# A change to a kernel

A Trainium2 kernel in Tile for eight cores. Each change is traced through the code before it is run; then its result is given, and at the end why.

## The inputs

From the reference program:

~~~python
kernel_name = 'mk_vit_tower_cls_d1_tok_img512_r4_3752cc'
~~~

The reference program's inputs, by name, type and shape, before any split over the cores:

~~~text
x: bfloat16 [64, 2, 104, 104]
cls_tok: bfloat16 [1, 1, 128]
L0_tok_gamma: bfloat16 [10, 104, 104]
L0_tok_beta: bfloat16 [10, 104, 104]
L0_tok_W: bfloat16 [128, 10, 8, 8]
L0_tok_b: bfloat16 [128]
L0_attn_Wq: bfloat16 [64, 128]
L0_attn_Wk: bfloat16 [64, 128]
L0_attn_Wv: bfloat16 [128, 128]
L0_attn_Wgk1: bfloat16 [16, 128]
L0_attn_Wgk2: bfloat16 [64, 16]
L0_attn_bgk2: bfloat16 [64]
L0_attn_gnorm_w: bfloat16 [32]
L0_attn_Wg: bfloat16 [128, 128]
L0_attn_Wo: bfloat16 [128, 128]
L0_ffn_router_w: bfloat16 [128, 8]
L0_ffn_w1: bfloat16 [8, 128, 512]
L0_ffn_b1: bfloat16 [8, 512]
L0_ffn_w2: bfloat16 [8, 512, 128]
L0_ffn_b2: bfloat16 [8, 128]
L0_ffn_gamma: bfloat16 [8, 128]
L0_ffn_beta: bfloat16 [8, 128]
~~~

## The kernel

This version passes the check below.

~~~python
import concourse.bass as bass
from concourse import mybir
from contextlib import ExitStack
BF = mybir.dt.bfloat16
F32 = mybir.dt.float32
U32 = mybir.dt.uint32
AF = mybir.ActivationFunctionType
OP = mybir.AluOpType
AX = mybir.AxisListType
NB = 8
T = 170
CHUNKS = ((0, 1, 2), (4, 5, 6), (3, 7))
NCH = len(CHUNKS)
CM = 3 * T
HC = 85
NPIX = 10 * 104 * 104
ALLAX = ("core_a", "core_b", "hbm")
def input_shard_spec():
    return {"x": (ALLAX, None, None, None)}
def kernel(tc, ins, outs):
    nc = tc.nc
    out = outs[0]
    with ExitStack() as st:
        cpool = st.enter_context(tc.sbuf_pool(name="const", bufs=1))
        wpool = st.enter_context(tc.sbuf_pool(name="work", bufs=2))
        pp = st.enter_context(tc.psum_pool(name="pp", bufs=2))
        def ctile(shape, dt, name):
            return cpool.tile(shape, dt, name=name)
        def ts(o, i, s1, s2, o0, o1=OP.bypass):
            nc.vector.tensor_scalar(o, i, s1, s2, o0, o1)
        ET = mybir.EngineType
        prologue = ExitStack()
        prologue.enter_context(tc.manual_schedule(engines={ET.PE, ET.Activation, ET.DVE, ET.Pool, ET.SP}))
        nc.scalar.preload_act_table_set("natural_log_exp_and_others")
        x = ins["x"]
        xt = ctile([104, 104, 104], BF, "xt")
        nc.vector.memset(xt[0:40, 0, :], 0.0)
        nc.vector.memset(xt[64:104, 103, :], 0.0)
        wtok = ctile([128, 640], BF, "wtok")
        nc.scalar.dma_start(out=wtok[:], in_=ins["L0_tok_W"].rearrange("e c i j -> e (c i j)"))
        gmk = ctile([104, 26, 104], BF, "gmk")
        gam = wpool.tile([104, 26, 104], BF, name="gam", tag="A")
        def dma_gb(eng, t, p0, nm, g):
            eng.dma_start(out=t[p0 + 8 * g:p0 + 8 * g + 8], in_=ins[nm][2 * g:2 * g + 2].rearrange("c (q i) w -> i (c q) w", i=8))
        xfl = x.rearrange("b c h w -> (b c h w)")
        shifts = [(0, 0), (4, -4), (4, 4), (-4, -4), (-4, 4)]
        def dma_x(bh):
            for g, (dr, dw) in enumerate(shifts):
                p0 = 64 * bh + 8 * g
                qa = 1 if (dr < 0 and bh == 0) else 0
                qb = 103 if (dr > 0 and bh == 1) else 104
                base = (bh * 104 + qa) * 832 + dr * 104 + dw
                nc.sync.dma_start(out=xt[p0:p0 + 8, qa:qb, :], in_=xfl[base:base + (qb - qa) * 832].rearrange("(q i w) -> i q w", i=8, w=104))
                wd, ws = max(0, -dw), max(0, dw)
                if qa:
                    nc.sync.dma_start(out=xt[p0 + 4:p0 + 8, 0, wd:wd + 100], in_=x[0, 0, 0:4, ws:ws + 100])
                if qb == 103:
                    nc.sync.dma_start(out=xt[p0:p0 + 4, 103, wd:wd + 100], in_=x[NB - 1, 1, 100:104, ws:ws + 100])
        for g in range(5):
            dma_gb(nc.scalar if g % 2 else nc.sync, gmk, 0, "L0_tok_gamma", g)
        xs = wpool.tile([128, 13, 104], BF, name="xs", tag="hid", bufs=2)
        nc.scalar.dma_start(out=xs[:], in_=x.rearrange("b c (k r) w -> (b c k) r w", r=13))
        dma_x(0)
        for g in range(5):
            dma_gb(nc.sync, gam, 0, "L0_tok_gamma", g)
        for g in range(5):
            dma_gb(nc.sync, gam, 64, "L0_tok_beta", g)
        for g in range(5):
            dma_gb(nc.sync, gmk, 64, "L0_tok_gamma", g)
        dma_x(1)
        ident = ctile([128, 128], BF, "ident")
        nc.gpsimd.memset(ident[:], 0.0)
        nc.gpsimd.affine_select(out=ident[:], in_=ident[:], pattern=[[-1, 128]], compare_op=OP.not_equal, fill=1.0, base=0, channel_multiplier=1)
        pi = ctile([128, 1], U32, "pi")
        nc.gpsimd.iota(pi[:], pattern=[[0, 1]], base=0, channel_multiplier=1)
        wc = wpool.tile([128, 8, 2, 104], BF, name="wc", tag="hid", bufs=2)
        nc.gpsimd.memset(wc[:, :, :, 40:64], 0.0)
        def ldw(name, shape, src, eng=nc.gpsimd):
            t = ctile(shape, BF, name)
            eng.dma_start(out=t[:], in_=src)
            return t
        tokb = ldw("tokb", [128, 1], ins["L0_tok_b"].rearrange("(e a) -> e a", a=1))
        cls = ldw("cls", [128, 1], ins["cls_tok"].rearrange("a b e -> e (a b)"))
        wgk1 = ldw("wgk1", [16, 128], ins["L0_attn_Wgk1"][:, :])
        wgk2 = ldw("wgk2", [64, 16], ins["L0_attn_Wgk2"][:, :])
        wq = ldw("wq", [64, 128], ins["L0_attn_Wq"][:, :])
        wk = ldw("wk", [64, 128], ins["L0_attn_Wk"][:, :])
        wv = ldw("wv", [128, 128], ins["L0_attn_Wv"][:, :])
        wg = ldw("wg", [128, 128], ins["L0_attn_Wg"][:, :])
        wo = ldw("wo", [128, 128], ins["L0_attn_Wo"][:, :])
        bgk = ldw("bgk", [64, 1], ins["L0_attn_bgk2"].rearrange("(e a) -> e a", a=1))
        gnw = ldw("gnw", [32, 1], ins["L0_attn_gnorm_w"].rearrange("(e a) -> e a", a=1))
        oh = ctile([128, NB], F32, "oh")
        nc.gpsimd.memset(oh[:], 1.0)
        nc.gpsimd.affine_select(out=oh[:], in_=oh[:], pattern=[[-16, NB]], compare_op=OP.is_ge, fill=0.0, base=0, channel_multiplier=1)
        nc.gpsimd.affine_select(out=oh[:], in_=oh[:], pattern=[[16, NB]], compare_op=OP.is_ge, fill=0.0, base=15, channel_multiplier=-1)
        onesn = ctile([128, 128], F32, "onesn")
        nc.gpsimd.memset(onesn[:], 1.0 / NPIX)
        cen = ctile([128, 128], BF, "cen")
        nc.gpsimd.memset(cen[:], -1.0 / 128)
        nc.gpsimd.affine_select(out=cen[:], in_=cen[:], pattern=[[-1, 128]], compare_op=OP.not_equal, fill=127.0 / 128, base=0, channel_multiplier=1)
        jm = ctile([128, 128], BF, "jm")
        nc.gpsimd.memset(jm[:], 1.0 / 128)
        padw = {}
        for nm in ("wqT", "wkT", "wgkT"):
            padw[nm] = ctile([128, 4, 32], BF, nm)
            nc.gpsimd.memset(padw[nm][:], 0.0)
        rst = ctile([128, CM], BF, "rst")
        nc.gpsimd.memset(rst[:], 1.0)
        nc.gpsimd.memset(rst[:].rearrange("p (c t) -> p c t", t=HC)[:, :, 0:1], 0.0)
        gbx = ctile([128, 2, 128], BF, "gbx")
        nc.vector.memset(gbx[:].bitcast(U32), 0)
        w2 = ctile([128, 32, 128], BF, "w2")
        w1 = ctile([128, 8, 512], BF, "w1")
        bb = ctile([40, 128], BF, "bb")
        nc.sync.dma_start(out=bb[0:32], in_=ins["L0_ffn_b1"].rearrange("e (k f) -> (e k) f", f=128))
        nc.sync.dma_start(out=bb[32:40], in_=ins["L0_ffn_b2"][:, :])
        w2d = ins["L0_ffn_w2"].rearrange("e (k f) d -> f (e k) d", f=128)
        w1d = ins["L0_ffn_w1"].rearrange("e d f -> d e f")
        for i in range(2):
            nc.sync.dma_start(out=w2[:, 16 * i:16 * i + 16], in_=w2d[:, 16 * i:16 * i + 16])
            nc.sync.dma_start(out=w1[:, 4 * i:4 * i + 4], in_=w1d[:, 4 * i:4 * i + 4])
        rw = ldw("rw", [128, 8], ins["L0_ffn_router_w"][:, :], nc.sync)
        for g in range(4):
            for i_, nm in enumerate(("L0_ffn_gamma", "L0_ffn_beta")):
                nc.sync.dma_start(out=gbx[32 * g:32 * g + 2, i_], in_=ins[nm].rearrange("(k g) d -> k g d", g=4)[:, g])
        eps = {}
        for v in (1e-7, 1e-5, 1e-6):
            eps[v] = ctile([128, 1], F32, "eps%d" % len(eps))
            nc.vector.memset(eps[v][:], v)
        onec = ctile([128, 1], F32, "onec")
        nc.vector.memset(onec[:], 1.0)
        wre = wtok[:].rearrange("e (g c i j) -> e c j g i", g=5, c=2, j=8)
        for c in range(2):
            for o in (0, 64):
                dst = wc[:, :, c, o:o + 40].rearrange("e j (g i) -> e j g i", g=5)
                if c:
                    nc.vector.tensor_copy(dst, wre[:, c])
                else:
                    nc.scalar.copy(dst, wre[:, c])
        gi = ctile([128, 3], U32, "gi")
        ts(gi[:, 0:1], pi[:], 3, 7, OP.logical_shift_right, OP.bitwise_and)
        ts(gi[:, 1:2], pi[:], 7, None, OP.bitwise_and)
        ts(gi[:, 2:3], pi[:], 31, None, OP.bitwise_and)
        gf = ctile([128, 3], F32, "gf")
        nc.vector.tensor_copy(gf[:], gi[:])
        pm = ctile([128, 8], F32, "pm")
        gc, ic = gf[:, 0:1], gf[:, 1:2]
        ts(pm[:, 4:5], gc, 1.0, None, OP.is_equal)
        nc.vector.scalar_tensor_tensor(pm[:, 0:1], gc, 3.0, pm[:, 4:5], OP.is_equal, OP.add)
        ts(pm[:, 5:6], gc, 2.0, None, OP.is_equal)
        nc.vector.scalar_tensor_tensor(pm[:, 1:2], gc, 4.0, pm[:, 5:6], OP.is_equal, OP.add)
        ts(pm[:, 6:7], ic, 4.0, None, OP.is_lt)
        nc.vector.scalar_tensor_tensor(pm[:, 2:3], gc, 3.0, pm[:, 6:7], OP.is_ge, OP.mult)
        nc.vector.tensor_tensor(pm[:, 4:5], pm[:, 4:5], pm[:, 5:6], OP.add)
        nc.vector.scalar_tensor_tensor(pm[:, 3:4], ic, 4.0, pm[:, 4:5], OP.is_ge, OP.mult)
        keep = ctile([128, 4], F32, "keep")
        ts(keep[:], pm[:, 0:4], -1.0, 1.0, OP.mult, OP.add)
        gmv = gmk[:].rearrange("p (c q) w -> p c q w", c=2)
        def edges(o):
            sl_ = slice(o, o + 40)
            for k_, v_ in ((0, gmk[sl_, :, 0:4]), (1, gmk[sl_, :, 100:104]), (2, gmv[sl_, :, 0, :]), (3, gmv[sl_, :, 12, :])):
                ts(v_, v_, keep[(0 if o == 0 else 64):o + 40, k_:k_ + 1], None, OP.mult)
        aw = ctile([128, 13], F32, "aw")
        nc.vector.memset(aw[:], 2.0)
        em = ctile([128, 4], F32, "em")
        ts(em[:, 0:1], ic, 0.0, None, OP.is_equal)
        ts(em[:, 1:2], ic, 7.0, None, OP.is_equal)
        ts(em[:, 2:3], gf[:, 2:3], 0.0, None, OP.is_equal)
        ts(em[:, 3:4], gf[:, 2:3], 1.0, None, OP.is_equal)
        ts(aw[:, 0:4], aw[:, 0:4], em[:, 0:1], None, OP.subtract)
        ts(aw[:, 9:13], aw[:, 9:13], em[:, 1:2], None, OP.subtract)
        edges(0)
        xq = wpool.tile([128, 13, 104], F32, name="xq", tag="z")
        nc.scalar.activation(xq[:], xs[:], AF.Square)
        wT = ctile([104, 8, 2, 128], BF, "wT")
        for half in range(2):
            p = pp.tile([104, 8, 128], BF, name="pwt", tag="a%d" % half)
            for k in range(8):
                nc.tensor.transpose(p[:, k], wc[:, 4 * half + k // 2, k % 2], ident[:])
            dst = wT[:, 4 * half:4 * half + 4].rearrange("p j c e -> p (j c) e")
            if half:
                nc.vector.tensor_copy(dst, p[:])
            else:
                nc.scalar.copy(dst, p[:])
        zt = xt[:].rearrange("p (b r) w -> p b r w", b=4)
        def zmul(eng, bh, bl):
            sl = slice(64 * bh, 64 * bh + 40)
            return eng.tensor_tensor(zt[sl, bl], zt[sl, bl], gmk[sl], OP.mult)
        for bl in range(3):
            zmul(nc.vector, 0, bl)
        R = ctile([128, 2, 13], F32, "R")
        E = ctile([128, 2, 2, 13], F32, "E")
        for s, src in enumerate((xs, xq)):
            nc.vector.tensor_reduce(R[:, s], src[:], AX.X, OP.add)
            for q, o in enumerate((0, 100)):
                nc.vector.tensor_reduce(E[:, q, s], src[:, :, o:o + 4], AX.X, OP.add)
        nc.vector.tensor_tensor(E[:, 0], E[:, 0], E[:, 1], OP.add)
        nc.vector.scalar_tensor_tensor(E[:, 0], R[:], 2.0, E[:, 0], OP.mult, OP.subtract)
        nc.vector.tensor_tensor(E[:, 0], E[:, 0], aw[:].unsqueeze(1).broadcast_to([128, 2, 13]), OP.mult)
        nc.vector.tensor_tensor(R[:], R[:], E[:, 0], OP.add)
        V = ctile([128, 2], F32, "V")
        nc.vector.tensor_reduce(V[:], R[:], AX.X, OP.add)
        Vb = ctile([128, 2, NB], F32, "Vb")
        nc.vector.tensor_tensor(Vb[:], oh[:].unsqueeze(1).broadcast_to([128, 2, NB]), V[:].unsqueeze(2).broadcast_to([128, 2, NB]), OP.mult)
        zv = zt.rearrange("p b (c q) (x j) -> p b c q x j", c=2, j=8)
        def tokens(ch, res):
            imgs = CHUNKS[ch]
            ni = len(imgs)
            pz = res["pz"]
            h = wpool.tile([128, ni, T], BF, name="h", tag="h")
            nc.gpsimd.tensor_copy(h[:, :, 0:1], cls[:].unsqueeze(1).broadcast_to([128, ni, 1]))
            t1 = wpool.tile([128, ni, 169], F32, name="t1", tag="t1", bufs=1)
            for q, b in enumerate(imgs):
                nc.vector.scalar_tensor_tensor(t1[:, q], Gs[:], nmr[:, b:b + 1], Bs[:], OP.mult, OP.add)
            for q, b in enumerate(imgs):
                nc.vector.scalar_tensor_tensor(h[:, q, 1:T], pz[q], trs[:, b:b + 1], t1[:, q], OP.mult, OP.add)
            res["h"] = h
            return h
        def conv(ch, res, tg):
            imgs = CHUNKS[ch]
            if len({b // 4 for b in imgs}) == 1:
                pz = pp.tile([128, len(imgs), 169], F32, name="pz", tag=tg)
                res["pz"] = [pz[:, q] for q in range(len(imgs))]
                order = [(q, j) for q in range(len(imgs)) for j in range(8)]
            else:
                res["pz"] = [pp.tile([128, 169], F32, name="pz%d" % q, tag=tg)[:] for q in range(len(imgs))]
                order = [(q, j) for j in range(8) for q in range(len(imgs))]
            for k, (q, j) in enumerate(order):
                bh, bl = imgs[q] // 4, imgs[q] % 4
                for c in range(2):
                    nc.tensor.matmul(res["pz"][q], lhsT=wT[64 * bh:64 * bh + 40, j, c, :],
                                     rhs=zv[64 * bh:64 * bh + 40, bl, c, :, :, j], start=(j + c == 0), stop=(j + c == 8),
                                     skip_group_check=True)
                if k % 4 == 3:
                    yield
        res = [{} for _ in CHUNKS]
        conv0 = conv(0, res[0], "a0")
        for _ in range(2):
            next(conv0)
        pG = pp.tile([128, 13, 13], F32, name="pG", tag="m", bufs=4)
        pB = pp.tile([128, 13, 13], F32, name="pB", tag="m", bufs=4)
        for j in range(8):
            for c in range(2):
                for p_, o in ((pG, 0), (pB, 64)):
                    gbv = gam[:].rearrange("p (c q) (x j) -> p c q x j", c=2, j=8)
                    nc.tensor.matmul(p_[:], lhsT=wT[o:o + 40, j, c, :], rhs=gbv[o:o + 40, c, :, :, j], start=(j + c == 0), stop=(j + c == 8))
        Gs = ctile([128, 169], F32, "Gs")
        nc.scalar.copy(Gs[:], pG[:].rearrange("p a b -> p (a b)"))
        tokbf = ctile([128, 1], F32, "tokbf")
        nc.scalar.copy(tokbf[:], tokb[:])
        Bs = ctile([128, 169], F32, "Bs")
        nc.scalar.activation(Bs[:], pB[:].rearrange("p a b -> p (a b)"), AF.Identity, bias=tokbf[:])
        for _ in range(3):
            next(conv0)
        pst = pp.tile([128, 2, NB], F32, name="pst", tag="m", bufs=4)
        nc.tensor.matmul(pst[:].rearrange("p s b -> p (s b)"), lhsT=onesn[:], rhs=Vb[:].rearrange("p s b -> p (s b)"), start=True, stop=True)
        for _ in conv0:
            pass
        edges(64)
        zmul(nc.gpsimd, 1, 2)
        mom = ctile([128, 2, NB], F32, "mom")
        nc.vector.tensor_copy(mom[:], pst[:])
        tv = ctile([128, NB], F32, "tv")
        nc.vector.tensor_tensor(tv[:], mom[:, 0], mom[:, 0], OP.mult)
        nc.vector.tensor_tensor(tv[:], mom[:, 1], tv[:], OP.subtract)
        trs = ctile([128, NB], F32, "trs")
        nc.scalar.activation(trs[:], tv[:], AF.Ln, bias=eps[1e-7][:])
        nc.scalar.activation(trs[:], trs[:], AF.Exp, scale=-0.5)
        nmr = ctile([128, NB], F32, "nmr")
        nc.vector.scalar_tensor_tensor(nmr[:], mom[:, 0], -1.0, trs[:], OP.mult, OP.mult)
        def tr(src, rows):
            cols = src.free_size()
            p = pp.tile([128, 128], BF, name="trp", tag="m", bufs=4)
            nc.tensor.transpose(p[:cols, :rows], src, ident[:rows, :rows])
            return p[:cols, :rows]
        def padT(src, name, scale):
            t = padw[name]
            ts(t[:, :, 0:16], tr(src, 64).rearrange("e (h k) -> e h k", h=4), scale, None, OP.mult)
            return t[:].rearrange("e h k -> e (h k)")
        wgk2T = ctile([16, 64], BF, "wgk2T")
        nc.vector.tensor_copy(wgk2T[:], tr(wgk2[:], 64))
        p = pp.tile([128, 64], F32, name="pgk", tag="m", bufs=4)
        nc.tensor.matmul(p[:], lhsT=wgk1[:], rhs=wgk2T[:], start=True, stop=True)
        nc.vector.tensor_copy(padw["wgkT"][:, :, 0:16], p[:].rearrange("e (h k) -> e h k", h=4))
        wgkTf = padw["wgkT"][:].rearrange("e h k -> e (h k)")
        wqT = padT(wq[:], "wqT", 0.25)
        wkT = padT(wk[:], "wkT", 1.0)
        wvT = ctile([128, 128], BF, "wvT")
        nc.scalar.copy(wvT[:], tr(wv[:], 128))
        wgT = ctile([128, 128], BF, "wgT")
        nc.scalar.copy(wgT[:], tr(wg[:], 128))
        selq = ctile([64, 4, 32], BF, "selq")
        nc.vector.memset(selq[:], 0.0)
        nc.vector.tensor_copy(selq[:, :, 0:16], ident[0:64, 0:64].rearrange("e (h k) -> e h k", h=4))
        selv = ctile([32, 4, 32], BF, "selv")
        nc.vector.tensor_copy(selv[:], ident[0:32, 0:32].unsqueeze(1).broadcast_to([32, 4, 32]))
        pvec = pp.tile([128, 2], F32, name="pvec", tag="m", bufs=4)
        nc.tensor.matmul(pvec[:, 0:1], lhsT=selq[:].rearrange("e h k -> e (h k)"), rhs=bgk[:], start=True, stop=True)
        nc.tensor.matmul(pvec[:, 1:2], lhsT=selv[:].rearrange("e h k -> e (h k)"), rhs=gnw[:], start=True, stop=True)
        vec = ctile([128, 2], F32, "vec")
        nc.vector.tensor_copy(vec[:], pvec[:])
        bgkf, gnf = vec[:, 0:1], vec[:, 1:2]
        woT = ctile([128, 128], BF, "woT")
        nc.scalar.mul(woT[:], tr(wo[:], 128), gnf)
        tokens(0, res[0])
        zmul(nc.vector, 1, 0)
        zmul(nc.vector, 1, 1)
        prologue.close()
        mask = ctile([HC, 3, HC], BF, "mask")
        nc.gpsimd.memset(mask[:], 1.0)
        for blk in (0, 2):
            nc.gpsimd.affine_select(out=mask[:, blk], in_=mask[:, blk], pattern=[[1, HC]], compare_op=OP.is_ge, fill=0.0, base=0, channel_multiplier=-1)
        j32 = ctile([128, 128], BF, "j32")
        nc.gpsimd.memset(j32[:], 0.0)
        for h in range(4):
            nc.gpsimd.memset(j32[32 * h:32 * h + 32, 32 * h:32 * h + 32], 1.0 / 32)
        voh = ctile([128, 2, 32], BF, "voh")
        nc.gpsimd.memset(voh[:], 0.0)
        for k in range(2):
            nc.gpsimd.memset(voh[:, k, k:k + 1], 1.0 / 128)
        wv8s = [ctile([HC, 2 * len(im), 4, 32], BF, "wv8_%d" % i) for i, im in enumerate(CHUNKS)]
        for t in wv8s:
            nc.gpsimd.memset(t[:].bitcast(U32), 0)
        mine = [ctile([HC, 2 * len(im), 128], BF, "mine%d" % i) for i, im in enumerate(CHUNKS)]
        every = [ctile([HC, 8, 256 * len(im)], BF, "every%d" % i) for i, im in enumerate(CHUNKS)]
        ffn = {}
        def ffn_weights():
            bm = ctile([40, 1], F32, "bm")
            nc.vector.tensor_reduce(bm[32:40], bb[32:40], AX.X, OP.add)
            ts(bm[32:40], bm[32:40], 1.0 / 128, None, OP.mult)
            ts(bb[32:40], bb[32:40], bm[32:40], None, OP.subtract)
            bT = ctile([128, 40], F32, "bT")
            nc.vector.tensor_copy(bT[:], tr(bb[:], 40))
            yield
            w2m = ctile([128, 32], F32, "w2m")
            w2mb = ctile([128, 32], BF, "w2mb")
            w2c = w2[:].rearrange("p (e k) d -> p e k d", e=8)
            gsel = ctile([128, 2, 128], BF, "gsel")
            for k in range(2):
                ts(gsel[:, k], gbx[:, 0], em[:, 2 + k:3 + k], None, OP.mult)
            ffn.update(w2c=w2c, bT=bT, gsel=gsel)
            yield
            for i in range(4):
                s8 = slice(8 * i, 8 * i + 8)
                hs = wpool.tile([128, 8, 64], BF, name="hs", tag="v")
                nc.vector.tensor_tensor(hs[:], w2[:, s8, 0:64], w2[:, s8, 64:128], OP.add)
                nc.vector.tensor_tensor(hs[:, :, 0:32], hs[:, :, 0:32], hs[:, :, 32:64], OP.add)
                nc.vector.tensor_reduce(w2m[:, s8], hs[:, :, 0:32], AX.X, OP.add)
                ts(w2mb[:, s8], w2m[:, s8], 1.0 / 128, None, OP.mult)
                nc.gpsimd.tensor_tensor(w2[:, s8], w2[:, s8], w2mb[:, s8].unsqueeze(2).broadcast_to([128, 8, 128]), OP.subtract)
                yield
        coll = []
        def attn(ch, res, tg):
            imgs = CHUNKS[ch]
            ni = len(imgs)
            n, nh = ni * T, 2 * ni
            def work(shape, dt, name, bufs=2):
                return wpool.tile(shape, dt, name=name, tag=name, bufs=bufs)
            def ptile(shape, name):
                return pp.tile(shape, F32, name=name, tag=tg)
            def layernorm(src_bf, epsv, dst):
                pc = ptile([128, n], "pc")
                nc.tensor.matmul(pc[:], lhsT=cen[:], rhs=src_bf, start=True, stop=True)
                sq = work([128, n], BF, "sq")
                nc.scalar.activation(sq[:], pc[:], AF.Square)
                yield
                pvv = ptile([128, n], "pvv")
                nc.tensor.matmul(pvv[:], lhsT=jm[:], rhs=sq[:], start=True, stop=True)
                r = work([128, n], F32, "r")
                nc.scalar.activation(r[:], pvv[:], AF.Ln, bias=eps[epsv][:])
                nc.scalar.activation(r[:], r[:], AF.Exp, scale=-0.5)
                nc.vector.tensor_tensor(dst, pc[:], r[:], OP.mult)
                yield
            h = res["h"] if "h" in res else tokens(ch, res)
            hf = h[:].rearrange("p a t -> p (a t)")
            yield
            hn = work([128, n], BF, "hn")
            yield from layernorm(hf, 1e-5, hn[:])
            pk = ptile([128, n], "pk")
            nc.tensor.matmul(pk[:], lhsT=wgkTf, rhs=hn[:], start=True, stop=True)
            a = work([128, n], F32, "ga")
            nc.scalar.activation(a[:], pk[:], AF.Abs, bias=bgkf)
            nc.scalar.activation(a[:], a[:], AF.Exp, scale=-1.0)
            nc.scalar.activation(a[:], a[:], AF.Ln, bias=onec[:])
            m = work([128, n], F32, "gm")
            ts(m[:], pk[:], bgkf, 0.0, OP.add, OP.min)
            yield
            pg = ptile([128, n], "pg")
            nc.tensor.matmul(pg[:], lhsT=wgT[:], rhs=hn[:], start=True, stop=True)
            sg = work([128, n], F32, "sg")
            nc.scalar.activation(sg[:], pg[:], AF.Exp, scale=-1.0)
            ts(sg[:], sg[:], 1e18, None, OP.min)
            nc.vector.tensor_tensor(m[:], m[:], a[:], OP.subtract)
            L = work([128, nh, HC], F32, "L", 1)
            nc.vector.tensor_tensor_scan(L[:].rearrange("p c t -> p (c t)"), rst[:, 0:n], m[:], 0.0, OP.mult, OP.add)
            yield
            D = m[:].rearrange("p (c t) -> p c t", t=HC)
            nc.vector.tensor_tensor(D, L[:], L[:, :, 42:43].broadcast_to([128, nh, HC]), OP.subtract)
            Df = m[:]
            nc.scalar.activation(sg[:], sg[:], AF.Ln, bias=onec[:])
            fx = work([128, ni, 1], F32, "fx")
            Lr = L[:].rearrange("p (b c) t -> p b c t", c=2)
            Dr = D.rearrange("p (b c) t -> p b c t", c=2)
            nc.vector.tensor_tensor(fx[:], Dr[:, :, 0, HC - 1:HC], Lr[:, :, 1, 42:43], OP.add)
            yield
            eq = a
            nc.scalar.activation(eq[:], Df, AF.Exp, scale=1.0 / 16)
            ek = work([128, n], F32, "r")
            nc.scalar.activation(ek[:], Df, AF.Exp, scale=-1.0 / 16)
            nc.scalar.activation(fx[:], fx[:], AF.Exp, scale=1.0 / 16)
            nc.scalar.activation(sg[:], sg[:], AF.Exp, scale=-1.0)
            gs = work([128, n], BF, "gs")
            nc.vector.tensor_tensor(gs[:], pg[:], sg[:], OP.mult)
            yield
            pq = ptile([128, n], "pq")
            nc.tensor.matmul(pq[:], lhsT=wqT, rhs=hn[:], start=True, stop=True)
            qi = work([128, ni, 2, HC], BF, "qi")
            nc.vector.tensor_tensor(qi[:].rearrange("p b c t -> p (b c t)"), pq[:], eq[:], OP.mult)
            pkk = ptile([128, n], "pkk")
            nc.tensor.matmul(pkk[:], lhsT=wkT, rhs=hn[:], start=True, stop=True)
            ki = work([128, ni, 2, HC], BF, "ki")
            nc.vector.tensor_tensor(ki[:].rearrange("p b c t -> p (b c t)"), pkk[:], ek[:], OP.mult)
            kc = work([128, ni, HC], BF, "kc")
            nc.vector.tensor_tensor(kc[:], ki[:, :, 0], fx[:].broadcast_to([128, ni, HC]), OP.mult)
            yield
            v = work([HC, ni, 2, 128], BF, "v")
            vf = v[:].rearrange("p b c d -> p (b c) d")
            for c0 in range(0, nh, 4):
                cn = min(4, nh - c0)
                pv4 = ptile([HC, cn, 128], "pv4")
                for c in range(cn):
                    nc.tensor.matmul(pv4[:, c], lhsT=hn[:, (c0 + c) * HC:(c0 + c + 1) * HC], rhs=wvT[:], start=True, stop=True)
                nc.scalar.copy(vf[:, c0:c0 + cn], pv4[:])
                yield
            A = work([HC, 4 * ni, 3, HC], BF, "A")
            for k, (hd, q0, nq) in enumerate([(hd, q0, min(2, ni - q0)) for hd in range(4) for q0 in range(0, ni, 2)]):
                sl = slice(32 * hd, 32 * hd + 32)
                psc = ptile([HC, nq, 3, HC], "psc")
                for i in range(nq):
                    q = q0 + i
                    for blk, (kt, qt) in enumerate(((ki[sl, q, 0], qi[sl, q, 0]), (kc[sl, q], qi[sl, q, 1]), (ki[sl, q, 1], qi[sl, q, 1]))):
                        nc.tensor.matmul(psc[:, i, blk], lhsT=kt, rhs=qt, start=True, stop=True)
                Ap = A[:, hd * ni + q0:hd * ni + q0 + nq]
                if k % 2:
                    nc.vector.tensor_tensor(Ap, psc[:], mask[:].unsqueeze(1).broadcast_to([HC, nq, 3, HC]), OP.mult)
                else:
                    nc.scalar.copy(Ap, psc[:])
                    for blk in (0, 2):
                        nc.gpsimd.affine_select(out=Ap[:, :, blk], in_=Ap[:, :, blk], pattern=[[0, nq], [1, HC]],
                                                compare_op=OP.is_ge, fill=0.0, base=0, channel_multiplier=-1)
                yield
            po = ptile([128, ni, 2, HC], "po")
            for hd in range(4):
                sl = slice(32 * hd, 32 * hd + 32)
                for q in range(ni):
                    Aq = A[:, hd * ni + q]
                    nc.tensor.matmul(po[sl, q, 0], lhsT=v[:, q, 0, sl], rhs=Aq[:, 0], start=True, stop=True, tile_position=(0, 32 * hd))
                    nc.tensor.matmul(po[sl, q, 1], lhsT=v[:, q, 0, sl], rhs=Aq[:, 1], start=True, stop=False, tile_position=(0, 32 * hd))
                    nc.tensor.matmul(po[sl, q, 1], lhsT=v[:, q, 1, sl], rhs=Aq[:, 2], start=False, stop=True, tile_position=(0, 32 * hd))
            pof = po[:].rearrange("p b c t -> p (b c t)")
            osq = work([128, n], BF, "sq")
            nc.scalar.activation(osq[:], pof, AF.Square)
            yield
            pms = ptile([128, n], "pms")
            nc.tensor.matmul(pms[:], lhsT=j32[:], rhs=osq[:], start=True, stop=True)
            lm = work([128, n], F32, "r")
            nc.scalar.activation(lm[:], pms[:], AF.Ln, bias=eps[1e-5][:])
            rm = work([128, n], BF, "rm")
            nc.scalar.activation(rm[:], lm[:], AF.Exp, scale=-0.5)
            nc.vector.tensor_tensor(gs[:], gs[:], rm[:], OP.mult)
            og = rm
            nc.vector.tensor_tensor(og[:], pof, gs[:], OP.mult)
            yield
            pa = ptile([128, n], "pa")
            nc.tensor.matmul(pa[:], lhsT=woT[:], rhs=og[:], start=True, stop=False)
            nc.tensor.matmul(pa[:], lhsT=ident[:], rhs=hf, start=False, stop=True)
            h2 = work([128, n], BF, "h2")
            nc.scalar.copy(h2[:], pa[:])
            yield
            xf = work([128, n], BF, "xf")
            yield from layernorm(h2[:], 1e-6, xf[:])
            pl = ptile([HC, nh, 8], "pl")
            for c in range(nh):
                nc.tensor.matmul(pl[:, c], lhsT=xf[:, c * HC:(c + 1) * HC], rhs=rw[:], start=True, stop=True)
            lg = work([HC, nh, 8], F32, "lg")
            nc.vector.tensor_copy(lg[:], pl[:])
            mx = work([HC, nh, 8], F32, "mx")
            for c in range(nh):
                nc.vector.max(mx[:, c], lg[:, c])
            ex = work([HC, nh, 8], F32, "ex")
            nc.vector.tensor_tensor(ex[:], lg[:], mx[:, :, 0:1].broadcast_to([HC, nh, 8]), OP.subtract)
            nc.scalar.activation(ex[:], ex[:], AF.Exp)
            nc.vector.tensor_tensor(lg[:], lg[:], mx[:, :, 1:2].broadcast_to([HC, nh, 8]), OP.is_ge)
            nc.vector.tensor_tensor(ex[:], ex[:], lg[:], OP.mult)
            dn = work([HC, nh], F32, "dn")
            nc.vector.tensor_reduce(dn[:], ex[:], AX.X, OP.add)
            nc.vector.reciprocal(dn[:], dn[:])
            wv8 = wv8s[ch]
            nc.vector.tensor_tensor(wv8[:, :, :, 0:2], ex[:].rearrange("p c (k g) -> p c g k", k=2),
                                    dn[:].unsqueeze(2).unsqueeze(3).broadcast_to([HC, nh, 4, 2]), OP.mult)
            pt = pp.tile([128, nh, 86], BF, name="pt", tag=tg)
            for c in range(nh):
                nc.tensor.transpose(pt[:, c, 0:HC], wv8[:, c].rearrange("p g k -> p (g k)"), ident[:HC, :HC])
            wTok = work([128, n], BF, "wTok")
            nc.vector.tensor_copy(wTok[:].rearrange("p (c t) -> p c t", c=nh), pt[:, :, 0:HC])
            res.update(h2=h2, xf=xf, wTok=wTok)
            yield
        def moe_a(ch, res):
            n = len(CHUNKS[ch]) * T
            xf = res["xf"]
            w2c, bT = ffn["w2c"], ffn["bT"]
            def ptile(name):
                return pp.tile([128, n], F32, name=name, tag="m", bufs=4)
            z = wpool.tile([128, 8, n], BF, name="z", tag="z")
            res["z"], res["sq"] = z, []
            def second(e, hid):
                p2 = ptile("p2")
                for f in range(4):
                    nc.tensor.matmul(p2[:], lhsT=w2c[:, e, f], rhs=hid[:, f], start=(f == 0), stop=(f == 3))
                nc.vector.scalar_tensor_tensor(z[:, e], p2[:], bT[:, 32 + e:33 + e], xf[:], OP.add, OP.add)
                sq = wpool.tile([128, n], BF, name="sqe", tag="sqe", bufs=10)
                (nc.vector if ch == NCH - 1 else nc.gpsimd).tensor_tensor(sq[:], z[:, e], z[:, e], OP.mult)
                res["sq"].append(sq)
            prev = None
            for e in range(8):
                hid = wpool.tile([128, 4, n], BF, name="hid", tag="hid", bufs=2)
                for f in range(4):
                    p1 = ptile("p1")
                    nc.tensor.matmul(p1[:], lhsT=w1[:, e, f * 128:(f + 1) * 128], rhs=xf[:], start=True, stop=True)
                    if f != 1 or e % 4 == 3:
                        nc.scalar.activation(hid[:, f], p1[:], AF.Relu, bias=bT[:, 4 * e + f:4 * e + f + 1])
                    else:
                        ts(hid[:, f], p1[:], bT[:, 4 * e + f:4 * e + f + 1], 0.0, OP.add, OP.max)
                    if f % 2:
                        yield
                if prev is not None:
                    second(e - 1, prev)
                    yield
                prev = hid
                if ch == NCH - 1 and e >= 4:
                    if e == 4:
                        early = moe_scale(ch, res, (0,), "a1", "a1")
                    for _ in range(2):
                        next(early, None)
            second(7, prev)
            if ch == NCH - 1:
                for _ in early:
                    pass
            yield
        def moe_scale(ch, res, ks, tg, vtag):
            n = len(CHUNKS[ch]) * T
            last = ch == NCH - 1
            wTok, z, gsel = res["wTok"], res["z"], ffn["gsel"]
            bufs = dict(tag=tg, bufs=4 if tg == "m" else 2)
            pvr = pp.tile([128, n], F32, name="pvr", tag=vtag)
            for k in ks:
                for g in range(4):
                    nc.tensor.matmul(pvr[32 * g:32 * g + 32], lhsT=voh[:, k], rhs=res["sq"][4 * k + g][:],
                                     start=(k == ks[0]), stop=(k == ks[-1]), tile_position=(0, 32 * g))
            r8 = wpool.tile([128, n], F32, name="r8", tag="r8", bufs=1)
            nc.scalar.activation(r8[:], pvr[:], AF.Ln, bias=eps[1e-6][:])
            nc.scalar.activation(r8[:], r8[:], AF.Exp, scale=-0.5)
            wr = wpool.tile([128, n], BF, name="wr", tag="wr", bufs=1)
            nc.vector.tensor_tensor(wr[:], r8[:], wTok[:], OP.mult)
            yield
            prev = None
            for k in ks:
                for g in range(4):
                    e = 4 * k + g
                    pb = pp.tile([128, n], F32, name="pb", **bufs)
                    nc.tensor.matmul(pb[:], lhsT=gsel[32 * g:32 * g + 32, k], rhs=wr[32 * g:32 * g + 32], start=True, stop=True, tile_position=(32 * g, 0))
                    nc.vector.tensor_tensor(z[:, e], pb[:], z[:, e], OP.mult)
                    if last and e == 1:
                        pac = pp.tile([128, n], F32, name="pac", tag="a0")
                        res["pac"] = pac
                        nc.tensor.matmul(pac[:], lhsT=ident[:], rhs=res["h2"][:], start=True, stop=False)
                        nc.tensor.matmul(pac[:], lhsT=gbx[:, 1], rhs=wTok[:], start=False, stop=False)
                    if last and prev is not None:
                        nc.tensor.matmul(res["pac"][:], lhsT=ident[:], rhs=z[:, prev], start=False, stop=False)
                    prev = e
                    yield
            if last:
                nc.tensor.matmul(res["pac"][:], lhsT=ident[:], rhs=z[:, prev], start=False, stop=(prev == 7))
        def moe_b(ch, res):
            imgs = CHUNKS[ch]
            ni = len(imgs)
            n = ni * T
            last = ch == NCH - 1
            h2, wTok, z = res["h2"], res["wTok"], res["z"]
            def ptile(shape, name, dt=F32):
                return pp.tile(shape, dt, name=name, tag="a1")
            yield from moe_scale(ch, res, (1,) if last else (0, 1), "m" if last else "a1", "a1")
            if last:
                pac = res["pac"]
            else:
                pac = ptile([128, n], "pac")
                nc.tensor.matmul(pac[:], lhsT=ident[:], rhs=h2[:], start=True, stop=False)
                nc.tensor.matmul(pac[:], lhsT=gbx[:, 1], rhs=wTok[:], start=False, stop=False)
                for e in range(8):
                    nc.tensor.matmul(pac[:], lhsT=ident[:], rhs=z[:, e], start=False, stop=(e == 7))
            ab = wpool.tile([128, n], BF, name="ab", tag="sq")
            nc.scalar.copy(ab[:], pac[:])
            yield
            av = ab[:].rearrange("p (b t two) -> p b two t", b=ni, two=2)
            pt = ptile([HC, 2 * ni, 128], "ptt", BF)
            for q in range(ni):
                for par in range(2):
                    nc.tensor.transpose(pt[:, 2 * q + par], av[:, q, par], ident[:])
            nc.scalar.copy(mine[ch][:], pt[:])
            if not coll:
                coll.append(st.enter_context(tc.collective(replica_groups=[list(range(8))], shared_outs=[e_[:] for e_ in every], sems=NCH)))
            cc = coll[0]
            cc.remote_dma_broadcast_einops(every[ch][:], mine[ch][:].rearrange("p a d -> p (a d)"), remote_sem=cc.sems[ch], repeat="R p f -> S p R f")
            cc.wait_inc(cc.sems[ch], 16, acquire=[every[ch][:]])
            ov = out.rearrange("(r b) (p a) d -> p r b (a d)", b=NB, a=2)
            ev = every[ch][:].rearrange("p r (q f) -> p r q f", q=ni)
            for q, b in enumerate(imgs):
                (nc.sync, nc.scalar)[q % 2].dma_start(out=ov[:, :, b], in_=ev[:, :, q])
            yield
        def zmuls2():
            for b in CHUNKS[2]:
                zmul(nc.gpsimd, b // 4, b % 4)
            return
            yield
        plan = {
            "c1": (conv(1, res[1], "a1"), (), 0),
            "t0": (attn(0, res[0], "a0"), (), 0),
            "t1": (attn(1, res[1], "a1"), ("c1",), 0),
            "z2": (zmuls2(), ("c1",), 6),
            "fw": (ffn_weights(), ("c1",), 2),
            "A0": (moe_a(0, res[0]), ("t0", "fw"), 0),
            "c2": (conv(2, res[2], "a0"), ("t0", "z2"), 0),
            "t2": (attn(2, res[2], "a0"), ("c2",), 0),
            "B0": (moe_b(0, res[0]), ("A0", "t1"), 4),
            "A1": (moe_a(1, res[1]), ("A0", "t1"), 0),
            "B1": (moe_b(1, res[1]), ("A1", "B0"), 4),
            "A2": (moe_a(2, res[2]), ("A1", "t2"), 0),
            "B2": (moe_b(2, res[2]), ("A2", "B1"), 0),
        }
        done, hold = set(), {k: v[2] for k, v in plan.items()}
        while len(done) < len(plan):
            for k, (g_, need, _) in plan.items():
                if k in done or not all(d in done for d in need):
                    continue
                if hold[k]:
                    hold[k] -= 1
                    continue
                try:
                    next(g_)
                except StopIteration:
                    done.add(k)
~~~

## The check

Each version is built for the chip and then run in the instruction-level simulator with its race detector on. The run must end, and the outputs must be finite and agree with the reference within bounds. A version can fail by a data race, a semaphore race, a deadlock, NaN or inf, wrong values, a read of memory that it has not written, or a refusal by the build. The simulator fills memory that was never written with NaN and refuses most reads of bytes that still belong to an earlier tile. Tile gives a tile its slot at its first write; tiles of one tag take their slots in the order in which the code first writes them, while other ready work may be reordered; a deadlock over slots is found when the kernel is built.

## Change 1, to the kernel above

~~~diff
--- before.py
+++ after.py
@@ -29,8 +29,7 @@
         def ts(o, i, s1, s2, o0, o1=OP.bypass):
             nc.vector.tensor_scalar(o, i, s1, s2, o0, o1)
         ET = mybir.EngineType
-        prologue = ExitStack()
-        prologue.enter_context(tc.manual_schedule(engines={ET.PE, ET.Activation, ET.DVE, ET.Pool, ET.SP}))
+        st.enter_context(tc.manual_schedule(engines={ET.PE, ET.Activation, ET.DVE, ET.Pool, ET.SP}))
         nc.scalar.preload_act_table_set("natural_log_exp_and_others")
         x = ins["x"]
         xt = ctile([104, 104, 104], BF, "xt")
@@ -209,7 +208,7 @@
             ni = len(imgs)
             pz = res["pz"]
             h = wpool.tile([128, ni, T], BF, name="h", tag="h")
-            nc.gpsimd.tensor_copy(h[:, :, 0:1], cls[:].unsqueeze(1).broadcast_to([128, ni, 1]))
+            nc.scalar.copy(h[:, :, 0:1], cls[:].unsqueeze(1).broadcast_to([128, ni, 1]))
             t1 = wpool.tile([128, ni, 169], F32, name="t1", tag="t1", bufs=1)
             for q, b in enumerate(imgs):
                 nc.vector.scalar_tensor_tensor(t1[:, q], Gs[:], nmr[:, b:b + 1], Bs[:], OP.mult, OP.add)
@@ -304,9 +303,6 @@
         woT = ctile([128, 128], BF, "woT")
         nc.scalar.mul(woT[:], tr(wo[:], 128), gnf)
         tokens(0, res[0])
-        zmul(nc.vector, 1, 0)
-        zmul(nc.vector, 1, 1)
-        prologue.close()
         mask = ctile([HC, 3, HC], BF, "mask")
         nc.gpsimd.memset(mask[:], 1.0)
         for blk in (0, 2):
@@ -348,7 +344,7 @@
                 nc.vector.tensor_tensor(hs[:, :, 0:32], hs[:, :, 0:32], hs[:, :, 32:64], OP.add)
                 nc.vector.tensor_reduce(w2m[:, s8], hs[:, :, 0:32], AX.X, OP.add)
                 ts(w2mb[:, s8], w2m[:, s8], 1.0 / 128, None, OP.mult)
-                nc.gpsimd.tensor_tensor(w2[:, s8], w2[:, s8], w2mb[:, s8].unsqueeze(2).broadcast_to([128, 8, 128]), OP.subtract)
+                nc.vector.tensor_tensor(w2[:, s8], w2[:, s8], w2mb[:, s8].unsqueeze(2).broadcast_to([128, 8, 128]), OP.subtract)
                 yield
         coll = []
         def attn(ch, res, tg):
@@ -362,6 +358,7 @@
             def layernorm(src_bf, epsv, dst):
                 pc = ptile([128, n], "pc")
                 nc.tensor.matmul(pc[:], lhsT=cen[:], rhs=src_bf, start=True, stop=True)
+                yield
                 sq = work([128, n], BF, "sq")
                 nc.scalar.activation(sq[:], pc[:], AF.Square)
                 yield
@@ -370,6 +367,7 @@
                 r = work([128, n], F32, "r")
                 nc.scalar.activation(r[:], pvv[:], AF.Ln, bias=eps[epsv][:])
                 nc.scalar.activation(r[:], r[:], AF.Exp, scale=-0.5)
+                yield
                 nc.vector.tensor_tensor(dst, pc[:], r[:], OP.mult)
                 yield
             h = res["h"] if "h" in res else tokens(ch, res)
@@ -389,6 +387,7 @@
             pg = ptile([128, n], "pg")
             nc.tensor.matmul(pg[:], lhsT=wgT[:], rhs=hn[:], start=True, stop=True)
             sg = work([128, n], F32, "sg")
+            yield
             nc.scalar.activation(sg[:], pg[:], AF.Exp, scale=-1.0)
             ts(sg[:], sg[:], 1e18, None, OP.min)
             nc.vector.tensor_tensor(m[:], m[:], a[:], OP.subtract)
@@ -459,6 +458,7 @@
                     nc.tensor.matmul(po[sl, q, 1], lhsT=v[:, q, 0, sl], rhs=Aq[:, 1], start=True, stop=False, tile_position=(0, 32 * hd))
                     nc.tensor.matmul(po[sl, q, 1], lhsT=v[:, q, 1, sl], rhs=Aq[:, 2], start=False, stop=True, tile_position=(0, 32 * hd))
             pof = po[:].rearrange("p b c t -> p (b c t)")
+            yield
             osq = work([128, n], BF, "sq")
             nc.scalar.activation(osq[:], pof, AF.Square)
             yield
@@ -468,6 +468,7 @@
             nc.scalar.activation(lm[:], pms[:], AF.Ln, bias=eps[1e-5][:])
             rm = work([128, n], BF, "rm")
             nc.scalar.activation(rm[:], lm[:], AF.Exp, scale=-0.5)
+            yield
             nc.vector.tensor_tensor(gs[:], gs[:], rm[:], OP.mult)
             og = rm
             nc.vector.tensor_tensor(og[:], pof, gs[:], OP.mult)
@@ -475,14 +476,16 @@
             pa = ptile([128, n], "pa")
             nc.tensor.matmul(pa[:], lhsT=woT[:], rhs=og[:], start=True, stop=False)
             nc.tensor.matmul(pa[:], lhsT=ident[:], rhs=hf, start=False, stop=True)
-            h2 = work([128, n], BF, "h2")
+            yield
+            h2 = work([128, n], BF, "h2", 3)
             nc.scalar.copy(h2[:], pa[:])
             yield
-            xf = work([128, n], BF, "xf")
+            xf = work([128, n], BF, "xf", 3)
             yield from layernorm(h2[:], 1e-6, xf[:])
             pl = ptile([HC, nh, 8], "pl")
             for c in range(nh):
                 nc.tensor.matmul(pl[:, c], lhsT=xf[:, c * HC:(c + 1) * HC], rhs=rw[:], start=True, stop=True)
+            yield
             lg = work([HC, nh, 8], F32, "lg")
             nc.vector.tensor_copy(lg[:], pl[:])
             mx = work([HC, nh, 8], F32, "mx")
@@ -490,7 +493,9 @@
                 nc.vector.max(mx[:, c], lg[:, c])
             ex = work([HC, nh, 8], F32, "ex")
             nc.vector.tensor_tensor(ex[:], lg[:], mx[:, :, 0:1].broadcast_to([HC, nh, 8]), OP.subtract)
+            yield
             nc.scalar.activation(ex[:], ex[:], AF.Exp)
+            yield
             nc.vector.tensor_tensor(lg[:], lg[:], mx[:, :, 1:2].broadcast_to([HC, nh, 8]), OP.is_ge)
             nc.vector.tensor_tensor(ex[:], ex[:], lg[:], OP.mult)
             dn = work([HC, nh], F32, "dn")
@@ -499,10 +504,12 @@
             wv8 = wv8s[ch]
             nc.vector.tensor_tensor(wv8[:, :, :, 0:2], ex[:].rearrange("p c (k g) -> p c g k", k=2),
                                     dn[:].unsqueeze(2).unsqueeze(3).broadcast_to([HC, nh, 4, 2]), OP.mult)
+            yield
             pt = pp.tile([128, nh, 86], BF, name="pt", tag=tg)
             for c in range(nh):
                 nc.tensor.transpose(pt[:, c, 0:HC], wv8[:, c].rearrange("p g k -> p (g k)"), ident[:HC, :HC])
-            wTok = work([128, n], BF, "wTok")
+            yield
+            wTok = work([128, n], BF, "wTok", 3)
             nc.vector.tensor_copy(wTok[:].rearrange("p (c t) -> p c t", c=nh), pt[:, :, 0:HC])
             res.update(h2=h2, xf=xf, wTok=wTok)
             yield
@@ -520,7 +527,7 @@
                     nc.tensor.matmul(p2[:], lhsT=w2c[:, e, f], rhs=hid[:, f], start=(f == 0), stop=(f == 3))
                 nc.vector.scalar_tensor_tensor(z[:, e], p2[:], bT[:, 32 + e:33 + e], xf[:], OP.add, OP.add)
                 sq = wpool.tile([128, n], BF, name="sqe", tag="sqe", bufs=10)
-                (nc.vector if ch == NCH - 1 else nc.gpsimd).tensor_tensor(sq[:], z[:, e], z[:, e], OP.mult)
+                nc.vector.tensor_tensor(sq[:], z[:, e], z[:, e], OP.mult)
                 res["sq"].append(sq)
             prev = None
             for e in range(8):
@@ -618,23 +625,23 @@
             for q, b in enumerate(imgs):
                 (nc.sync, nc.scalar)[q % 2].dma_start(out=ov[:, :, b], in_=ev[:, :, q])
             yield
-        def zmuls2():
-            for b in CHUNKS[2]:
-                zmul(nc.gpsimd, b // 4, b % 4)
-            return
-            yield
+        def zmuls(b, eng):
+            for b_ in b:
+                zmul(eng, b_ // 4, b_ % 4)
+                yield
         plan = {
-            "c1": (conv(1, res[1], "a1"), (), 0),
+            "z1": (zmuls((4, 5), nc.vector), (), 1),
             "t0": (attn(0, res[0], "a0"), (), 0),
+            "c1": (conv(1, res[1], "a1"), ("z1",), 2),
+            "z2": (zmuls(CHUNKS[2], nc.gpsimd), (), 0),
             "t1": (attn(1, res[1], "a1"), ("c1",), 0),
-            "z2": (zmuls2(), ("c1",), 6),
-            "fw": (ffn_weights(), ("c1",), 2),
+            "fw": (ffn_weights(), ("c1",), 4),
             "A0": (moe_a(0, res[0]), ("t0", "fw"), 0),
             "c2": (conv(2, res[2], "a0"), ("t0", "z2"), 0),
             "t2": (attn(2, res[2], "a0"), ("c2",), 0),
-            "B0": (moe_b(0, res[0]), ("A0", "t1"), 4),
+            "B0": (moe_b(0, res[0]), ("A0", "t1"), 0),
             "A1": (moe_a(1, res[1]), ("A0", "t1"), 0),
-            "B1": (moe_b(1, res[1]), ("A1", "B0"), 4),
+            "B1": (moe_b(1, res[1]), ("A1", "B0"), 0),
             "A2": (moe_a(2, res[2]), ("A1", "t2"), 0),
             "B2": (moe_b(2, res[2]), ("A2", "B1"), 0),
         }
~~~

### Trace

1. The diff, in order.
 - `manual_schedule` is entered on `st`, so all five engines keep code order to the end, and `prologue.close()` goes.
 - `tokens`: the class column of `h` is written by ScalarE instead of Pool.
 - The two vector `zmul` calls (images 4, 5) leave the prologue.
 - `ffn_weights`: the `w2` subtraction moves from Pool to VectorE.
 - `attn`: more yields; `h2`, `xf` and `wTok` go from 2 to 3 slots.
 - `moe_a`: all squares go to VectorE.
 - `zmuls` replaces `zmuls2`; the plan gains `z1`, and holds and order change.

2. Does c1 still read multiplied pixels? CHUNKS[1] is (4, 5, 6). Image 6 comes from `zmul(nc.gpsimd, 1, 2)` in the prologue after `edges(64)`. Images 4 and 5 come from `z1`, and "c1" needs "z1". Images 3 and 7 come from `z2`, needed by "c2". Each image is multiplied exactly once, before its conv in code order. Images 0, 1, 2 are unchanged.

3. New operands. `nc.scalar.copy` of a broadcast bf16 column is SBUF to SBUF. The `w2` subtraction and the squares are VectorE ops with SBUF inputs starting at partition 0. The `zmul` for images 4 and 5 has both inputs at partition 64, so the different-quadrant hazard that the Trainium skill's VectorE page gives does not arise. `h` gets column 0 from ScalarE and columns 1..169 from VectorE, all before `hf` is used.

4. With every engine in code order, a slot wait can hang if the release comes later in code order. The test: walking the code sequentially, is a slot free at every first write? If so, every wait points backward and no cycle exists. Rounds of the plan loop are therefore counted.
 - z1: hold in round 1, steps in 2 and 3, done in 4.
 - c1: holds in 4 and 5, six yields in 6..11, done in 12.
 - t0: step k in round k. For ni=3: tokens 1, layernorm 2..5, pk 6, pg 7, scan 8, D 9, eq/ek 10, q/k 11, v 12..13, eight A steps 14..21, po 22, osq 23, pms 24, og 25, pa 26, h2 27, layernorm 28..31, pl 32, 33, 34, 35, pt 36, wTok 37, end 38.
 - t1: starts in round 12, step k in round 11+k, end 49.
 - fw: holds 12..15, steps 16 and 17, `hs` in 18..21, done 22.
 - A0: 2+21+1 = 24 yields, rounds 38..61, done 62.
 - c2: rounds 38..41, done 42. t2: from 42, 32 yields, done 74.
 - B0 and A1 start in 62; A1 ends in 86. B1 and A2 start in 86.

5. `L` has one slot: is it live in two chunks? t0 writes it in round 8 and last reads it in 9. t1 writes it in 19 and reads it in 20. t2 reaches it after 42. No overlap. `t1`, also one slot, is consumed inside `tokens`.

6. Tag "v" has two slots and is shared with `hs`. v of t0 lives in rounds 12..22, `hs` runs in 18..21, v of t1 starts in 23. During 18..21 one slot holds v and each `hs` finishes its VectorE reads within its step, so the other slot serves all four, taken as a free slot. By 23 both are free. Had fw run two rounds or more later, v of t1 would have met it; with hold 4 it does not.

7. Other two-slot work tags. t2 needs c2, which needs t0, so at most two attns run together, and each holds one tile of "r" (layernorm, `ek`, `lm`), "sq", "ga", "gm", "sg", "rm" and "A" at a time. `gam` on tag "A" was read in the prologue. `ab` uses "sq": B0 needs t1, so its only companion is t2, and B1 and B2 follow it. `h` of t2 comes after `pa` of t0. The three tags raised to 3 slots have three tiles in all, so they never wait.

8. PSUM tags. Tag a0: in t0 at most `pc`+`pvv` or `po`+`pms`, two slots. The new yield between `r` and the product keeps `pc` for longer, but nobody else uses a0 then. c2 takes both slots for its two `pz` after t0; `tokens(2)` reads them before `pc` is written. The last `pac` comes after t2. Tag a1: c1 holds one, t1 at most two, B0 only after t1. B1 and the early part of A2 share a1, but each `pvr`, `pb`, `pac`, `ptt` is written and read inside one step. Tag m: `p1`, `p2`, `pb` are also consumed within a step. Total 2+2+4 = 8 banks.

9. `sqe` has 10 slots: B0 dropped its hold of 4. A0 leaves 8 live. In round 62, B0 comes before A1 in the plan, and its first step issues all eight `pvr` reads, releasing them. A1 makes its first square later. In 86, A1 ends, B1 then takes its first step before A2. Good at both handovers. Removing the hold makes this earlier, not later.

10. `wr` and `r8` have one slot. `wr` of B1 is live from round 86 to its eighth scale step, 94. A2 reaches `early` after 2+9+2 yields plus the one following `second(3)`: its e=4 tail runs in round 98 or 99, past 94. `early` ends inside A2, before B2. `z`: z0 is released by B0 in about round 73, before A2 writes z2; z1 and z2 then hold both slots. `hid`: `second(e-1)` frees the older tile before hid e+1 is written.

11. Collective. `remote_dma_broadcast_einops` comes before `cc.wait_inc` in each B, on all cores alike, so every core's send precedes its own wait. B0, B1, B2 stay ordered by plan, and `cc.sems[0..2]` each keep one broadcast, since `moe_b` takes `cc.sems[ch]`. An output DMA on the scalar queue may delay later ScalarE work but depends only on earlier sends. How the builder treats `tc.collective` inside `manual_schedule` is not in the printed lines.

12. Space. The three extra slots add 3 × 1024 = 3072 bytes. Constants come to about 101,000 bytes (`every` 32,768, `xt` 21,632, `w1`+`w2` 16,384) and work to about 99,000 (z 16,320, A 12,288, sqe 10,240), about 200,000 in all, against about 208 KiB. That is over 5 KiB of room.

13. Weighing. No data path changed value, each read has an earlier writer, and the sequential walk finds a free slot each time. The riskiest access is `hs` on tag "v" between the two attention chunks, closed by `"fw": (ffn_weights(), ("c1",), 4)`, which ends it in round 21, ahead of round 23. The remaining doubt is a miscounted overlap or the collective under manual order. The forecast is a pass.

Verdict before the run: it passes the check (chance of passing: 80 in 100).

### Result

The version passed the check.

## Why change 1 passed

A near version deadlocked:

~~~text
concourse.bass_interp.DeadlockException: Deadlock detected!
Tile h2_1378 (needed by I-1379, InstTensorCopy from kernel.py::481) is waiting for a slot of tag 'h2' (without tag= or offset=, a tile's tag is its name) of pool 'work' (bufs=2); all of that tag's slots are held by h2_827, h2_969.
If the tiles on a line above must be live at the same time, raise bufs= for their tag or give some of them another tag.
Core 0, ins I-1385, InstActivation from kernel.py::539 deadlocked waiting for instruction I-1379, InstTensorCopy from kernel.py::481 to start in instruction I-1385
[cut]
~~~

From that version to this one:

~~~diff
--- before.py
+++ after.py
@@ -478,8 +478,8 @@
             nc.tensor.matmul(pa[:], lhsT=ident[:], rhs=hf, start=False, stop=True)
             yield
-            h2 = work([128, n], BF, "h2")
+            h2 = work([128, n], BF, "h2", 3)
             nc.scalar.copy(h2[:], pa[:])
             yield
-            xf = work([128, n], BF, "xf")
+            xf = work([128, n], BF, "xf", 3)
             yield from layernorm(h2[:], 1e-6, xf[:])
             pl = ptile([HC, nh, 8], "pl")
@@ -510,5 +510,5 @@
                 nc.tensor.transpose(pt[:, c, 0:HC], wv8[:, c].rearrange("p g k -> p (g k)"), ident[:HC, :HC])
             yield
-            wTok = work([128, n], BF, "wTok")
+            wTok = work([128, n], BF, "wTok", 3)
             nc.vector.tensor_copy(wTok[:].rearrange("p (c t) -> p c t", c=nh), pt[:, :, 0:HC])
             res.update(h2=h2, xf=xf, wTok=wTok)
~~~

The place closest to breaking is the third chunk's `h2`. `manual_schedule` on `st` now holds all five engines to code order, so a slot wait can hang if the release comes later in code order.

Walking the plan loop, `t2` starts in round 42 and writes its `h2` in its 22nd step, round 63. `B0` starts in round 62. It spends rounds 62 to 70 in `moe_scale`, and only in round 71 reads the first chunk's tile, with `nc.tensor.matmul(pac[:], lhsT=ident[:], rhs=h2[:], start=True, stop=False)`. The second chunk's tile waits for `B1`, later still. Three tiles are therefore live at once.

With two slots the third copy waits for that `pac` matmul. On TensorE the matmul comes after `t2`'s own layernorm matmul of round 64, which reads the missing `h2`. That is a cycle. The message shows it: `h2_1378` waits while `h2_827` and `h2_969` hold both slots. The later activation I-1385 waits for I-1379 to start.

`h2 = work([128, n], BF, "h2", 3)` gives each of the three tiles its own slot. In the same hunk, `xf` would have fitted in two by this count: `A0` last reads it in round 61 and `t2` first writes its own in round 67. That variant was not run.

The deciding rule, one live tile per slot under fixed order, comes from the code and the message.

On a chip. No chip run of this version is shown, and a pass in the simulator leaves that open.

The trace in hindsight. The forecast was right. Step 7 decided it: "three tiles in all, so they never wait". It did not work out that `h2` needs all three.

Step 6 is false in "v of t1 would have met it". The first `v` is dead after round 22 and each `hs` is consumed within its step, so one `v` and one `hs` fit two slots even with `fw` two rounds later.

Step 13 is false in "closed by" the hold of 4; one live `v` beside one `hs` closes it.

Step 10 is false in "about round 73" (the last read of z0 is in round 71) and in "round 98 or 99" (`early` starts in round 100). Both orders still hold.

The pass settles step 11's open doubt: the collective builds under `manual_schedule`.

To carry over. When a change fixes the code order of every engine to the end of a kernel, count for each tag whether the last read of the oldest tile precedes, in code order, the first write that needs its slot; here `h2` crosses from `attn` to `moe_b` and needs three slots.
